# Attention probabilities: the high and low f16 halves are stored, transposed and consumed as two separate streams

A Trainium2 kernel in raw Bass, reviewed for correctness before it was run.

## The reference

~~~python
import numpy as np
import jax
import jax.numpy as jnp
def _softmax(x, axis=-1):
    return jax.nn.softmax(x, axis=axis)
def _gelu(x):
    return jax.nn.gelu(x, approximate=True)
def _silu(x):
    return jax.nn.silu(x)
def _sigmoid(x):
    return jax.nn.sigmoid(x)
def _layernorm(x, axis=-1, eps=1e-05):
    m = jnp.mean(x, axis=axis, keepdims=True)
    v = jnp.var(x, axis=axis, keepdims=True)
    return (x - m) / jnp.sqrt(v + eps)
def _scatter_add(tgt, idx, src, axis=0):
    return tgt.at[idx].add(src)
def _segment_sum(src, seg, n):
    return jax.ops.segment_sum(src, seg, n)
kernel_name = 'mk_recurrent_d1_jaxref_r4_57ef6a'
def setup_inputs(seed: int=0):
    np.random.seed(seed)
    _w = jnp.asarray
    def _L0_attn_setup():
        import jax, jax.numpy as jnp
        import numpy as np
        import math
        NUM_HEADS = 8
        EMB = 256
        HEAD_DIM = 128
        B, T = (1, 1024)
        def sinusoidal_pe(T, d, dtype=jnp.float32):
            pos = jnp.arange(T, dtype=dtype)[:, None]
            inv_freq = jnp.exp(-math.log(10000.0) * jnp.arange(0, d, 2, dtype=dtype) / d)
            ang = pos * inv_freq[None, :]
            pe = jnp.zeros((T, d), dtype=dtype)
            pe = pe.at[:, 0::2].set(jnp.sin(ang))
            pe = pe.at[:, 1::2].set(jnp.cos(ang))
            return pe
        key = jax.random.key(seed)
        ks = jax.random.split(key, 6)
        s = lambda fan_in: 1.0 / math.sqrt(fan_in)
        x = jax.random.normal(ks[0], (B, T, EMB), dtype=jnp.float32)
        Wq = jax.random.normal(ks[1], (EMB, NUM_HEADS * HEAD_DIM), dtype=jnp.float32) * s(EMB)
        bq = jax.random.normal(ks[2], (NUM_HEADS * HEAD_DIM,), dtype=jnp.float32) * s(EMB)
        Wkv = jax.random.normal(ks[3], (EMB, 2 * HEAD_DIM), dtype=jnp.float32) * s(EMB)
        bkv = jax.random.normal(ks[4], (2 * HEAD_DIM,), dtype=jnp.float32) * s(EMB)
        Wo = jax.random.normal(ks[5], (NUM_HEADS * HEAD_DIM, EMB), dtype=jnp.float32) * s(NUM_HEADS * HEAD_DIM)
        return {'x': x, 'Wq': Wq, 'bq': bq, 'Wkv': Wkv, 'bkv': bkv, 'Wo': Wo}
    _L0_attn_in = _L0_attn_setup()
    def _L0_ffn_setup():
        import jax, jax.numpy as jnp
        import numpy as np
        NEG_INF = -1e+30
        def _moe_forward(x, router_w, router_b, w1, b1, w2, b2, top_k=2):
            B, S, D = x.shape
            E = router_w.shape[1]
            logits = jnp.einsum('bsd,de->bse', x, router_w) + router_b
            top_vals, top_idx = jax.lax.top_k(logits, top_k)
            keep = jax.nn.one_hot(top_idx, E, dtype=logits.dtype).sum(-2) > 0
            sparse_logits = jnp.where(keep, logits, NEG_INF)
            gating = jax.nn.softmax(sparse_logits, axis=-1)
            xf = x.reshape(-1, D)
            gf = gating.reshape(-1, E)
            h = jax.nn.relu(jnp.einsum('td,edh->eth', xf, w1) + b1[:, None, :])
            y = jnp.einsum('eth,ehd->etd', h, w2) + b2[:, None, :]
            out = jnp.einsum('etd,te->td', y, gf)
            return out.reshape(B, S, D)
        key = jax.random.key(seed)
        ks = jax.random.split(key, 5)
        B, S, D, E, H = (2, 512, 256, 8, 1024)
        scale = 0.02
        return {'x': jax.random.normal(ks[0], (B, S, D), dtype=jnp.float32), 'router_w': jax.random.normal(ks[1], (D, E), dtype=jnp.float32) * scale, 'router_b': jnp.zeros((E,), dtype=jnp.float32), 'w1': jax.random.normal(ks[2], (E, D, H), dtype=jnp.float32) * scale, 'b1': jnp.zeros((E, H), dtype=jnp.float32), 'w2': jax.random.normal(ks[3], (E, H, D), dtype=jnp.float32) * scale, 'b2': jnp.zeros((E, D), dtype=jnp.float32)}
    _L0_ffn_in = _L0_ffn_setup()
    _d = {'L0_attn_x': _L0_attn_in['x'], 'L0_attn_Wq': _L0_attn_in['Wq'], 'L0_attn_bq': _L0_attn_in['bq'], 'L0_attn_Wkv': _L0_attn_in['Wkv'], 'L0_attn_bkv': _L0_attn_in['bkv'], 'L0_attn_Wo': _L0_attn_in['Wo'], 'L0_ffn_router_w': _L0_ffn_in['router_w'], 'L0_ffn_router_b': _L0_ffn_in['router_b'], 'L0_ffn_w1': _L0_ffn_in['w1'], 'L0_ffn_b1': _L0_ffn_in['b1'], 'L0_ffn_w2': _L0_ffn_in['w2'], 'L0_ffn_b2': _L0_ffn_in['b2']}
    _x0 = _d['L0_attn_x']
    _d['L0_attn_x'] = jax.random.normal(jax.random.fold_in(jax.random.key(seed), 1), (4, 1024, 256), dtype=_x0.dtype)
    del _x0
    return _d
def reference(L0_attn_x, L0_attn_Wq, L0_attn_bq, L0_attn_Wkv, L0_attn_bkv, L0_attn_Wo, L0_ffn_router_w, L0_ffn_router_b, L0_ffn_w1, L0_ffn_b1, L0_ffn_w2, L0_ffn_b2):
    def _L0_attn_ref(x, Wq, bq, Wkv, bkv, Wo):
        import jax, jax.numpy as jnp
        import numpy as np
        import math
        NUM_HEADS = 8
        EMB = 256
        HEAD_DIM = 128
        B, T = (1, 1024)
        def sinusoidal_pe(T, d, dtype=jnp.float32):
            pos = jnp.arange(T, dtype=dtype)[:, None]
            inv_freq = jnp.exp(-math.log(10000.0) * jnp.arange(0, d, 2, dtype=dtype) / d)
            ang = pos * inv_freq[None, :]
            pe = jnp.zeros((T, d), dtype=dtype)
            pe = pe.at[:, 0::2].set(jnp.sin(ang))
            pe = pe.at[:, 1::2].set(jnp.cos(ang))
            return pe
        Bsz, Tlen, E = x.shape
        q = (x @ Wq + bq).reshape(Bsz, Tlen, NUM_HEADS, HEAD_DIM)
        kv = x @ Wkv + bkv
        k, v = (kv[..., :HEAD_DIM], kv[..., HEAD_DIM:])
        q = jnp.transpose(q, (0, 2, 1, 3))
        pe = sinusoidal_pe(Tlen, HEAD_DIM, x.dtype)
        q = q + pe[None, None, :, :]
        k = k + pe[None, :, :]
        scale = 1.0 / math.sqrt(HEAD_DIM)
        scores = jnp.einsum('bhqd,bkd->bhqk', q, k) * scale
        causal = jnp.tril(jnp.ones((Tlen, Tlen), dtype=bool))
        scores = jnp.where(causal[None, None, :, :], scores, jnp.finfo(scores.dtype).min)
        probs = jax.nn.softmax(scores, axis=-1)
        attn = jnp.einsum('bhqk,bkd->bhqd', probs, v)
        out = jnp.transpose(attn, (0, 2, 1, 3)).reshape(Bsz, Tlen, NUM_HEADS * HEAD_DIM)
        return out @ Wo
    def _L0_ffn_ref(x, router_w, router_b, w1, b1, w2, b2):
        import jax, jax.numpy as jnp
        import numpy as np
        NEG_INF = -1e+30
        def _moe_forward(x, router_w, router_b, w1, b1, w2, b2, top_k=2):
            B, S, D = x.shape
            E = router_w.shape[1]
            logits = jnp.einsum('bsd,de->bse', x, router_w) + router_b
            top_vals, top_idx = jax.lax.top_k(logits, top_k)
            keep = jax.nn.one_hot(top_idx, E, dtype=logits.dtype).sum(-2) > 0
            sparse_logits = jnp.where(keep, logits, NEG_INF)
            gating = jax.nn.softmax(sparse_logits, axis=-1)
            xf = x.reshape(-1, D)
            gf = gating.reshape(-1, E)
            h = jax.nn.relu(jnp.einsum('td,edh->eth', xf, w1) + b1[:, None, :])
            y = jnp.einsum('eth,ehd->etd', h, w2) + b2[:, None, :]
            out = jnp.einsum('etd,te->td', y, gf)
            return out.reshape(B, S, D)
        return _moe_forward(x, router_w, router_b, w1, b1, w2, b2, top_k=2)
    x = L0_attn_x
    xn = _layernorm(x, axis=-1)
    s = _L0_attn_ref(xn, L0_attn_Wq, L0_attn_bq, L0_attn_Wkv, L0_attn_bkv, L0_attn_Wo)
    g = _silu(_L0_ffn_ref(xn, L0_ffn_router_w, L0_ffn_router_b, L0_ffn_w1, L0_ffn_b1, L0_ffn_w2, L0_ffn_b2))
    x = x + s * g
    return x
_drawn_inputs = setup_inputs
def setup_inputs(seed=0):
    import zlib
    import numpy as np
    out = dict(_drawn_inputs(seed))
    spreads = {'L0_ffn_router_b': (0.0, 0.8), 'L0_ffn_b1': (0.0, 0.8), 'L0_ffn_b2': (0.0, 0.8)}
    factors = {'L0_attn_Wq': 5.256,
     'L0_attn_bq': 8.0,
     'L0_attn_Wkv': 3.946,
     'L0_attn_bkv': 8.0,
     'L0_attn_Wo': 3.833,
     'L0_ffn_router_w': 4.453,
     'L0_ffn_w1': 5.74,
     'L0_ffn_w2': 4.607}
    for name, (base, spread) in spreads.items():
        noise = np.random.default_rng([zlib.crc32(name.encode()), seed]).standard_normal(out[name].shape)
        drawn = base * np.exp(spread * noise) if base else spread * noise
        out[name] = jnp.asarray(drawn.astype(out[name].dtype))
    for name, factor in factors.items():
        out[name] = (out[name] * factor).astype(out[name].dtype)
    return out
~~~

## The kernel before

This version passed the check below.

Parts that the change does not touch are left out, as marked.

~~~python
from contextlib import ExitStack
import numpy as np
import concourse.bass as bass
from concourse import mybir
F32, F16, BF16, I32, U32 = (mybir.dt.float32, mybir.dt.float16, mybir.dt.bfloat16, mybir.dt.int32,
                            mybir.dt.uint32)
ALU, ACT, AX = mybir.AluOpType, mybir.ActivationFunctionType, mybir.AxisListType
ds = bass.ds
P = 128
WS = 64.0
EPS = 1e-5
MASKED = -3.0e38
FAR = -3.0e38
HEADS, HD = 8, 128
BLK = 256
PASSES = ((0, 0), (0, 1), (1, 0))
C_ID, C_MASK, C_UP, C_E = 0, P, 2 * P, 3 * P
def constants(tokens, experts, seq):
    most = tokens // BLK
    pairs, units = tokens // P - 1, 2 * tokens // P + experts - 1
    q, k = np.arange(P)[:, None], np.arange(P)[None, :]
    c = np.concatenate([
# ... lines 23 to 50 left out
def build(nc, x, wq, bq, wkv, bkv, wo, rw, rb, w1, b1, w2, b2, cst, pe, out):
    NB_, T, D = x.shape
    N = NB_ * T
    NT = N // P
    E, _, H = w1.shape
    DC, HT = D // P, H // P
    QT = T // P
    MOST = N // BLK
    TWIN = N // P - 1
    UNITS = 2 * N // P + E - 1
    NBLK = UNITS - TWIN
    C_TH, C_BL = C_E + E, C_E + E + 2 * MOST
    C_FU = C_BL + UNITS
    C_LN, C_TK = C_FU + NBLK, C_FU + NBLK + P
    C_TRI = C_TK + NT
    TRI = (NT + 1) * E
    CW = C_TRI + NT * E // P * TRI
    SC = float(HD) ** -0.25
    SLOTS = UNITS * P
    W1, W2 = DC * H, HT * D
    WE = 2 * W1 + 2 * W2
    B_Q, B_K = E * HT, E * HT + HEADS
    PIECES = 8
    FIRST = 2 * PIECES
# ... lines 75 to 77 left out
    xp_d = nc.dram_tensor("xn_split", (N, 2 * D), F16, kind="Internal").ap()
    xp_v = xp_d.rearrange("(n p) d -> p n d", p=P)
    rows_d = nc.dram_tensor("expert_rows", (SLOTS, 2 * D), F16, kind="Internal").ap()
    y_d = nc.dram_tensor("expert_outputs", (SLOTS, D), F32, kind="Internal").ap()
    y_v = y_d.rearrange("(k p) d -> p k d", p=P)
    xT_d = nc.dram_tensor("xn_turned", (NB_ - 1, P, QT * 2 * DC * P), F16, kind="Internal").ap()
    kq_d = nc.dram_tensor("first_kq", (P, 4, 512), F32, kind="Internal").ap()
    wo_d = nc.dram_tensor("wo_split", (P, 2, HEADS, D), F16, kind="Internal").ap()
    def tensors(ctx):
        def pb(name, shape, dt):
            return ctx.enter_context(nc.psum_tensor(name, shape, dt))
        def sem(name):
            return ctx.enter_context(nc.semaphore(name))
# ... lines 91 to 130 left out
    wl = [whole.enter_context(nc.semaphore(f"w_loaded{i}")) for i in range(2)]
    ws_, wh_, wd_ = (whole.enter_context(nc.semaphore(s)) for s in ("w_scaled", "w_high", "w_done"))
    who_ = whole.enter_context(nc.semaphore("who_known"))
    own_ = whole.enter_context(nc.semaphore("owners_known"))
    wh0_ = whole.enter_context(nc.semaphore("first_w_high"))
    gx_ = [whole.enter_context(nc.semaphore(f"x_gathered{i}")) for i in range(4)]
    st_ = [whole.enter_context(nc.semaphore(f"x_kept{i}")) for i in range(4)]
    xs_ = whole.enter_context(nc.semaphore("xn_stored"))
    y_o = [whole.enter_context(nc.semaphore(f"y_stored{i}")) for i in range(3)]
    xk_ = whole.enter_context(nc.semaphore("xT_kept"))
    wk_ = whole.enter_context(nc.semaphore("wo_kept"))
    ld = [whole.enter_context(nc.semaphore(f"rows_in{i}")) for i in range(3)]
    pe_, kqs_, kql_, kqt_, kqa_, kqb_ = (whole.enter_context(nc.semaphore(s)) for s in (
        "positions_in", "kq_stored", "kq_loaded", "kq_positions", "kq_hi", "kq_lo"))
    eu_ = whole.enter_context(nc.semaphore("e_up"))
    AHEAD = 8
    WQ, WO = E * PIECES, E * PIECES + 4
    ALL = WO + 4
# ... lines 149 to 158 left out
    PLAIN = TWIN - (NBLK - TWIN)
    ORDER = list(range(PLAIN)) + [b for j in range(NBLK - TWIN) for b in (PLAIN + j, TWIN + j)]
# ... lines 161 to 163 left out
    FLOW = [m for n in range(NBLK) for m in units_of(n)]
# ... lines 165 to 205 left out
    def split(eng, p):
# ... lines 207 to 216 left out
        eng.wait_ge(wh_, p - FIRST + 1)
        eng.tensor_tensor(lo, full, hi, ALU.subtract).then_inc(wd_, 1)
    def raw_of(q):
        full = w_raw[q // PIECES][:, q % PIECES, :]
        return full.rearrange("p (g d) -> p g d", d=halves(q)[2]) if halves(q)[2] else full
    def first_low(eng, q):
        hi, lo, _ = halves(q)
        eng.wait_ge(wh0_, q + 1)
        eng.scalar_tensor_tensor(lo, raw_of(q), WS, hi, ALU.mult, ALU.subtract).then_inc(wd_, 1)
    def put_wo(eng, i):
        eng.dma_start(wo_d[:, :, 2 * i:2 * i + 2, :], wo_b[:, :, :, :]).then_inc(wk_, 16)
    with whole:
        front(nc, locals())
        attention(nc, locals())
GROUPS = ((7,), (6, 0), (5, 1), (4, 2), (3,))
BUF = (0, 1, 0, 1, 2)
BACK = (3, 3, 2, 2, 5)
PAIRS = (3, 0, 2, 1)
GROUP_OF = {u: (i, sum(w + 1 for w in g[:g.index(u)]) * P) for i, g in enumerate(GROUPS) for u in g}
TURNED_ORDER = (1, 3, 0, 2, 4)
GROUP_AT = {i: sum(2 * (u + 1) for g in TURNED_ORDER[:x] for u in GROUPS[g]) for x, i in enumerate(TURNED_ORDER)}
TURNED_AT = {u: GROUP_AT[i] + 2 * o // P for u, (i, o) in GROUP_OF.items()}
def landed(k):
    return 16 * (k // 4 + 1)
class Jobs:
    def __init__(self, heads):
        self.at, self.order, self.bank = {}, [], []
        for k in range(5 * heads):
            n, i = k // 5, k % 5
            b = n // HEADS
            job, bank = None, "J"
            if n == 0:
                job = (("Q", 1, 0), ("Q", 1, 1), ("V", 0, 0), ("V", 0, 1), ("Q", 2, 0))[i]
                bank = ("J", "O0", "O1", "J", "O0")[i]
            elif n == 1 and i < 3:
                job, bank = ("Q", 2 + (i + 1) // 2, (i + 1) % 2), "JSJ"[i]
            elif i in (0, 2) and n + 2 < heads:
# ... lines 254 to 260 left out
    def issued(self, k):
        return sum(1 for s in self.at if s < k)
    def turned(self, q):
        return sum(1 for p in range(q + 1) if self.order[p][0] != "V")
    def freed(self, q):
        return max((p + 1 for p in range(q) if self.bank[p] == self.bank[q]), default=0)
    def count(self, kind, m):
        return self.order.index((kind, m, 1)) + 1
def routing(v, ctx, sem, psU):
    T, QT, D, DC, E, NT, NBLK, UNITS, MOST, TWIN = (v[k] for k in ("T", "QT", "D", "DC", "E", "NT", "NBLK", "UNITS", "MOST", "TWIN"))
    SC, HT, PIECES, CW, C_TH, C_BL, C_FU, C_LN, C_TK, C_TRI, TRI = (v[k] for k in ("SC", "HT", "PIECES", "CW", "C_TH", "C_BL", "C_FU", "C_LN", "C_TK", "C_TRI", "TRI"))
# ... lines 272 to 276 left out
    COLS, PER, HALF = 2 * NT, 8, NT // 2
    CHUNKS, TWOS, LOADS = COLS // PER, NT // 2, 8
    BY_POOL = (0, 2, 4, 6)
    BY_DMA = (1, 3, 5, 7, 9, 11)
    BY_PE = tuple(p for p in range(TWOS) if p not in BY_DMA)
    OUT_DVE = (TWOS - 3, TWOS - 1)
    PARTS = NT * E // P
    ROWS = E * HT + HEADS + 2
# ... lines 285 to 352 left out
    def before(p, some):
        return sum(1 for i in range(p + 1) if i in some)
    def turned(p):
        return xTb_next[:, 2 * p:2 * p + 2] if p < QT // 2 else xT[:, 2 * p - QT:2 * p - QT + 2]
    def out_done(eng, p):
# ... lines 358 to 366 left out
    def on_tensor(eng):
        def turn(e):
            p = BY_PE[e]
            low_done(eng, p)
# ... lines 371 to 373 left out
            for t in range(2):
                for h in range(2):
                    for c in range(DC):
                        at = (4 * t + 2 * h + c) * P
                        mm = eng.transpose(bank[:, at:at + P], xp[:, 2 * p + t, h, c * P:(c + 1) * P], id16[:, :])
            mm.then_inc(s_t, 1)
        def logits(p):
            out_done(eng, p)
# ... lines 382 to 388 left out
            if p == TWOS - 1:
                mm.then_inc(s_lg, 1)
        def project(r):
            eng.wait_ge(s_ks, 6)
            j, k = r % 2, 0
            for a, b in PASSES:
                for c in range(DC):
# ... lines 396 to 398 left out
                    k += 1
            mm.then_inc(s_kp, 1)
        def counts():
            eng.wait_ge(s_one, 1)
            eng.wait_ge(s_pick, 1)
            for h in range(PARTS):
                mm = eng.matmul(psJ[:, h * P:(h + 1) * P], M16[:, h * P:(h + 1) * P], one16[:, :], start=True, stop=True)
            mm.then_inc(s_tot, 1)
            eng.wait_ge(s_tab, 4)
            eng.wait_ge(s_t16, 1)
            for h in range(PARTS):
                eng.matmul(psR, tot16[:, h * P:(h + 1) * P], tri16[:, h, :], start=(h == 0), stop=False)
            eng.matmul(psR[:, 0:NT * E], up16[:, :], M16[:, :], start=False, stop=True).then_inc(s_cnt, 1)
        def place(s):
            eng.wait_ge(s_oh, s + 1)
# ... lines 414 to 416 left out
            if s == CHUNKS - 1:
                mm.then_inc(s_sp, 1)
        eng.wait_ge(s_cc, 4)
        eng.wait_ge(s_rl, 1)
# ... lines 421 to 440 left out
    def on_scalar(eng):
        def high(p):
# ... lines 443 to 446 left out
            sl = slice(2 * p, 2 * p + 2)
            eng.activation(xp[:, sl, 0, :], x_all[:, sl, :], ACT.Copy).then_inc(s_xh, 1)
        def out(p):
            eng.wait_ge(s_t, BY_PE.index(p) + 1)
            eng.activation(turned(p).rearrange("p t h n -> p (t h n)"), turn_bank[BY_PE.index(p) % 4].bitcast(F16), ACT.Copy).then_inc(s_ea, 1)
        def root(k):
            sl = slice(k * HALF, (k + 1) * HALF)
            eng.wait_ge(s_var, k + 1)
            eng.activation(rs[:, 0, sl], mv[:, sl, 1], ACT.Sqrt, bias=eps[:, :]).then_inc(s_sd, 1)
        def weights(q):
            eng.wait_ge(s_w[q // 4], 16)
            eng.activation(halves(q)[0], v["raw_of"](q), ACT.Copy, scale=WS).then_inc(wh0_, 1)
        eng.dma_start(c_sb[:, 0:C_TRI], cst[:, 0:C_TRI]).then_inc(s_c, 16)
        for dst, src in ((rw_s[:, :, :], rw.rearrange("(c p) e -> p c e", p=P)),
# ... lines 461 to 463 left out
                         (brow[E * HT + HEADS:, :], bkv.rearrange("(h p) -> h p", p=P))):
            eng.dma_start(dst, src).then_inc(s_br, 16)
        eng.dma_start(c_sb[:, C_TRI:], cst[:, C_TRI:]).then_inc(s_ct, 16)
        eng.wait_ge(s_z, 1)
        eng.activation(ex[:, 2, 0:1], eps[:, :], ACT.Sqrt)
        eng.wait_ge(s_c, 16)
        for dst, src in ((id16[:, :], c_sb[:, 0:P]), (idb[:, :], c_sb[:, 0:P]), (maskb[:, :], c_sb[:, P:2 * P]),
                         (up16[:, :], c_sb[:, 2 * P:3 * P])):
            eng.activation(dst, src, ACT.Copy).then_inc(s_cc, 1)
        eng.wait_ge(s_br, 80)
        eng.activation(rw_p[:, 0], rw_s[:, :, :], ACT.Copy, scale=WS).then_inc(s_rh, 1)
        behind = {2: 0, 4: 2, 6: 4, 8: 6, 10: 8, 12: 10, 14: 12}
        root(0)
        high(0)
        root(1)
        for p in range(1, TWOS):
# ... lines 480 to 482 left out
            if p == 9:
                eng.wait_ge(s_b, 1)
                eng.activation(bias[:, 0:E * HT], psJ[:, 0:E * HT], ACT.Copy).then_inc(s_bz, 1)
                eng.activation(bias[:, E * HT:ROWS - 1], psJ[:, E * HT:ROWS - 1], ACT.Copy, scale=SC).then_inc(s_bz, 1)
                eng.activation(bias[:, ROWS - 1:], psJ[:, ROWS - 1:ROWS], ACT.Copy).then_inc(s_bz, 1)
        out(TWOS - 2)
        eng.wait_ge(s_ct, 16)
        for dst, src in ((tri16[:, :, :], c_sb[:, C_TRI:].rearrange("p (h t) -> p h t", t=TRI)),
                         (lane16[:, :, :], lanes.unsqueeze(2).to_broadcast([P, P, PER])),
                         (unit16[:, :, :], units.unsqueeze(2).to_broadcast([P, UNITS, PER])), (ids16[:, :], ids)):
            eng.activation(dst, src, ACT.Copy).then_inc(s_tab, 1)
        for q in range(PIECES):
            weights(q)
# ... lines 496 to 501 left out
        for r in range(4):
            eng.wait_ge(s_kp, r + 1)
            eng.activation(kq_f[:, r, :], flat[r], ACT.Copy, scale=SC / WS).then_inc(s_kc, 1)
        eng.wait_ge(s_kc, 4)
        eng.dma_start(kq_d, kq_f[:, :, :]).then_inc(kqs_, 16)
    def on_vector(eng):
# ... lines 508 to 540 left out
        def low(p):
            sl = slice(2 * p, 2 * p + 2)
            eng.wait_ge(s_xh, p + 1)
            eng.tensor_tensor(xp[:, sl, 1, :], x_all[:, sl, :], xp[:, sl, 0, :], ALU.subtract).then_inc(s_ld, 1)
        def out(p):
            eng.wait_ge(s_t, BY_PE.index(p) + 1)
            eng.tensor_copy(turned(p).rearrange("p t h n -> p (t h n)"), turn_bank[BY_PE.index(p) % 4].bitcast(F16)).then_inc(s_ed, 1)
        def wide_e(a):
            return a.unsqueeze(2).to_broadcast([P, NT, E])
        numbers = c_sb[:, 3 * P:3 * P + E].unsqueeze(1).to_broadcast([P, NT, E])
        cnt = psR[:, NT * E:(NT + 1) * E]
        def choose(i):
# ... lines 553 to 564 left out
            else:
                eng.tensor_tensor(M16[:, :].rearrange("p (n e) -> p n e", e=E), oh0[:, :, :], oh1[:, :, :],
                                  ALU.add).then_inc(s_pick, 1)
                eng.tensor_tensor(ex[:, 2, :], m_[1][:, :], m_[0][:, :], ALU.subtract).then_inc(s_diff, 1)
        def gates():
            eng.wait_ge(s_e, 1)
            link(eng.tensor_scalar(ex[:, 1, :], ex[:, 0, :], 1.0, None, ALU.add))
            link(eng.reciprocal(gate[:, 0, :], ex[:, 1, :]))
            step(eng.tensor_tensor(gate[:, 1, :], ex[:, 0, :], gate[:, 0, :], ALU.mult))
        def blocks():
            cm = cmpb[:, 0:2 * MOST * E].rearrange("p (j e k) -> p j e k", j=2, e=E)
            eng.wait_ge(s_cnt, 1)
# ... lines 577 to 636 left out
        eng.wait_ge(s_rh, 1)
        eng.scalar_tensor_tensor(rw_p[:, 1], rw_s[:, :, :], WS, rw_p[:, 0], ALU.mult, ALU.subtract).then_inc(s_rl, 1)
        normal(1)
        low(0)
# ... lines 641 to 667 left out
    def on_gpsimd(eng):
# ... lines 669 to 676 left out
        for i, (full, p) in enumerate(((wkv_f, wkv_p), (wq_f, wq_p))):
# ... lines 678 to 680 left out
            eng.wait_ge(s_ks, 3 * i + 2)
            eng.tensor_tensor(p[:, 1], full[:, :, :], p[:, 0], ALU.subtract).then_inc(s_ks, 1)
        eng.wait_ge(xs_, 64)
        eng.wait_ge(v["who_"], 1)
# ... lines 685 to 720 left out
def experts(v, ctx, sem, psU, psY):
# ... lines 722 to 725 left out
    FIRST = v["FIRST"]
# ... lines 727 to 729 left out
    KQ_AT = {NBLK - 10 + 2 * r: r for r in range(4)}
    R, U, PAIR = 2 * P, 6, HT // 2
# ... lines 732 to 773 left out
    def on_tensor(eng):
# ... lines 775 to 777 left out
        def up(n, g, k):
# ... lines 779 to 784 left out
            if g % 2 and k == 3 * DC - 1:
                mm.then_inc(up_, 1)
        def down(n, t, g, k):
            a, b = PASSES[k]
# ... lines 789 to 791 left out
            if t == len(units_of(n)) - 1 and g == HT - 1 and k == 2:
                mm.then_inc(dn_, 1)
        def rooms(n, g):
            if n < NBLK and g % 2 == 0 and PAIR * n + g // 2 >= U:
# ... lines 796 to 862 left out
    def on_vector(eng):
        def split(n, q):
# ... lines 865 to 871 left out
            eng.wait_ge(hh_, w + 1)
            eng.tensor_tensor(lo, full, hi, ALU.subtract).then_inc(hl_, 1)
        def rows(n):
            e = expert(eng, n)
# ... lines 876 to 887 left out
        for n in range(NBLK):
            for q in range(PAIR):
# ... lines 890 to 898 left out
                if q == 0 and n - 1 in KQ_AT:
                    r = KQ_AT[n - 1]
                    eng.wait_ge(kqa_, r + 1)
                    eng.scalar_tensor_tensor(kq(r)[0][:, 1], kq_t[:, :], kq(r)[1], kq(r)[0][:, 0], ALU.add, ALU.subtract).then_inc(kqb_, 1)
        rows(NBLK - 2)
        rows(NBLK - 1)
# ... lines 905 to 917 left out
def front(nc, v):
    with ExitStack() as ctx:
        def sem(name):
            return ctx.enter_context(nc.semaphore(name))
        psU = [ctx.enter_context(nc.psum_tensor(f"psU{i}", [P, 2, 2 * P], F32)) for i in range(6)]
        psY = [ctx.enter_context(nc.psum_tensor(f"psY{i}", [P, 2, 2 * P], F32)) for i in range(2)]
# ... lines 924 to 945 left out
def attention(nc, v):
    T, QT, D, DC, E, NT, NBLK, UNITS = (v[k] for k in ("T", "QT", "D", "DC", "E", "NT", "NBLK", "UNITS"))
# ... lines 948 to 950 left out
    NH = 4 * HEADS
    TILES = NT - QT
    LAST = 5 * NH
    jobs = Jobs(NH)
    B_V, X_PARTS = B_K + 1, 8
    seq = list(range(TILES, NT)) + list(range(TILES))
    turn_of = {c: s for s, c in enumerate(seq)}
    with ExitStack() as ctx:
        area = Arena(nc, v["early"].at)
        def pb(name, shape, dt):
            return ctx.enter_context(nc.psum_tensor("b_" + name, shape, dt))
        def sem(name):
            return ctx.enter_context(nc.semaphore("b_" + name))
# ... lines 964 to 972 left out
        Q = [v["Q0"]] + [sb(f"Q{i}", [P, 2, T], F16) for i in range(1, 3)]
        ph = [sb(f"ph{i}", [P, 2 * T], F16) for i in range(4)]
        yg = [sb(f"yg{i}", [P, 2, D], F32) for i in range(3)]
        fb = [sb(f"f{i}", [P, D], F32) for i in range(2)]
        thb = [sb(f"th{i}", [P, D], F32) for i in range(2)]
        Gb = [sb(f"G{i}", [P, D], F32) for i in range(2)]
        outs = [sb(f"outs{i}", [P, 2, HEADS, T], F16) for i in range(2)]
        pT = sb("pT", [P, QT * (QT + 1), P], F16)
        pr = [sb(f"pr{i}", [P, T], F32) for i in range(3)]
        nmax, rsum, rrec = (sb(s, [P, 8], F32) for s in ("nmax", "rsum", "rrec"))
        GD = sb("G_last", [P, QT, D], F32)
        assert area.at <= v["top_at"]
        over = Arena(nc, q_at)
        fin = over.take("b_x_last", [P, QT, D], F32)
        psS = [pb("psS0", [P, 2, 512], F32), pb("psS1", [P, 2, 512], F32), pb("psS2", [P, 1, 512], F32)]
        psO = [pb(f"psO{i}", [P, 512], F32) for i in range(2)]
        o_bank = [t[:, :].rearrange("p (g q) -> p g q", q=2 * P) for t in psO]
        psJ = pb("psJ", [P, 512], F32)
        row_bank = [psS[0][:, 0, :], psS[0][:, 1, :], psS[1][:, 0, :], psS[1][:, 1, :]]
        job_bank = {"J": psJ[:, :], "O0": psO[0][:, :], "O1": psO[1][:, :], "S": psS[2][:, 0, :]}
        (sc_, mx_, ex_, rc_, ha_, lo_, pv_, ah_, al_, jm_, jp_, jh_, jl_, om_, ob_, of_) = map(sem, (
            "scores", "maxima", "exponentials", "reciprocals", "p_hi", "p_lo",
            "values", "o_hi", "o_lo", "job_matmul", "job_pe", "job_hi", "job_lo", "o_rows", "bank_rows", "bank_out"))
        tp = [sem(f"turned{i}") for i in range(4)]
        xl = [sem(f"xT_in{i}") for i in range(2)]
        yl = [sem(f"y_in{i}") for i in range(3)]
        xq = [sem(f"x_in{i}") for i in range(3)]
        xo = [sem(f"x_out{i}") for i in range(3)]
        u0_, f_, th_, G_, ot_, oa_, xf_, fo_, fl_, wol = map(sem, (
            "f_first", "f_whole", "f_tanh", "f_gated", "o_gated", "o_added", "x_last_in", "last_out", "last_pair_out", "wo_in"))
        block = ctx.enter_context(nc.Block())
        def o_half(n, half, a):
            o = outs[n // HEADS % many][:, a, n % HEADS, :].rearrange("p (g q) -> p g q", q=2 * P)
            return o[:, 1:3, :] if half else o[:, 0:4:3, :]
        def wide(u):
            i, o = GROUP_OF[u]
            return i, o, (u + 1) * P
        @block.tensor
        def _(eng):
            def proj(out, lhs, rhs):
                k = 0
                for a, b in PASSES:
                    for c in range(DC):
                        mm = eng.matmul(out, lhs(a, c), rhs(b, c), start=(k == 0), stop=(k == 3 * DC - 1))
                        k += 1
                return mm
            def project(kind, m, j, bank):
                b = m // HEADS if kind == "Q" else m
# ... lines 1021 to 1031 left out
            def scores(n, i):
# ... lines 1033 to 1043 left out
                kb = kp[n // HEADS % many]
                for u in GROUPS[i]:
                    o = GROUP_OF[u][1]
                    w_all = (u + 1) * P
                    for lo in range(0, w_all, 512):
                        w = min(512, w_all - lo)
                        last = lo + w == w_all
                        dst = psS[BUF[i]][:, (o + lo) // 512, (o + lo) % 512:(o + lo) % 512 + w]
                        for kk, (a, c) in enumerate(PASSES):
                            mm = eng.matmul(dst, Q[n % 3][:, a, u * P:(u + 1) * P], kb[:, c, lo:lo + w],
                                            start=(kk == 0), stop=(kk == 2 and not last))
                        if last:
                            mm = eng.matmul(dst[:, w - P:w], idb[:, :], maskb[:, :], start=False, stop=True)
                mm.then_inc(sc_, 1)
            def values(n, s):
                g = PAIRS[s]
                if n and s % 2 == 0:
                    eng.wait_ge(al_, 2 * (n - 1) + s // 2 + 1)
                if n % HEADS == 0 and s == 0:
                    eng.wait_ge(jl_, jobs.order.index(("Q", 2, 0)) + 1 if n == 0 else jobs.count("V", n // HEADS))
                vb = vp[n // HEADS % many]
                for u in (2 * g, 2 * g + 1):
                    k = 5 * n + GROUP_OF[u][0]
                    eng.wait_ge(tp[k % 4], landed(k))
                u, dst = 2 * g, o_bank[s // 2][:, g // 2, :]
                both = dst.rearrange("p (t q) -> p t q", q=P)
                for j in range(u + 1):
                    for kk, (a, c) in enumerate(PASSES):
                        at = TURNED_AT[u] + c * (u + 1) + j
                        hop = TURNED_AT[u + 1] + c * (u + 2) + j - at
                        eng.matmul(both, vb[:, a, j, :], pT[:, at:at + hop + 1:hop, :], start=(j == 0 and kk == 0), stop=False)
                for kk, (a, c) in enumerate(PASSES):
                    mm = eng.matmul(dst[:, P:2 * P], vb[:, a, u + 1, :], pT[:, TURNED_AT[u + 1] + c * (u + 2) + u + 1, :],
                                    start=False, stop=(kk == 2))
                mm.then_inc(pv_, 1)
            def o_tile(c):
                t, b = c % QT, c // QT
                if c == 0:
                    eng.wait_ge(wol, 16)
                eng.wait_ge(al_, 2 * HEADS * (b + 1))
                if c:
                    eng.wait_ge(ot_, c)
                for h in range(HEADS):
                    for kk, (a, e) in enumerate(PASSES):
                        mm = eng.matmul(psJ[:, 0:D], outs[b % many][:, a, h, t * P:(t + 1) * P], wo_p[:, e, h, :],
                                        start=(h == 0 and kk == 0), stop=(h == HEADS - 1 and kk == 2))
                mm.then_inc(om_, 1)
            def rows_out(j, h0, h1):
                ob = outs[(NH // HEADS - 1) % many]
                for i in (2 * j, 2 * j + 1):
                    dst = row_bank[j][:, (i % 2) * D:(i % 2 + 1) * D]
                    for h in range(h0, h1):
                        for kk, (a, e) in enumerate(PASSES):
                            mm = eng.matmul(dst, ob[:, a, h, i * P:(i + 1) * P], wo_p[:, e, h, :],
                                            start=(i == 2 * j and h == 0 and kk == 0),
                                            stop=(i == 2 * j + 1 and h == HEADS - 1 and kk == 2))
                if h1 == HEADS:
                    mm.then_inc(ob_, 1)
            for n in range(NH):
                for i in range(5):
# ... lines 1104 to 1116 left out
                    if i == 4 and n > HEADS:
                        eng.wait_ge(jl_, jobs.issued(k + 1))
                        o_tile(n - HEADS - 1)
            eng.wait_ge(ex_, LAST - 2)
            eng.wait_ge(al_, 2 * (NH - 2))
            rows_out(0, 0, HEADS - 2)
            o_tile(TILES - 1)
            eng.wait_ge(ex_, LAST - 1)
            eng.wait_ge(al_, 2 * (NH - 1))
            rows_out(0, HEADS - 2, HEADS - 1)
# ... lines 1127 to 1140 left out
        def _(eng):
            def expo(k):
                eng.wait_ge(mx_, k + 1)
                if k >= 3:
                    eng.wait_ge(lo_, k - 2)
                for x, u in enumerate(GROUPS[k % 5]):
                    i, o, w = wide(u)
                    at = 2 * (k % 4) + x
                    a = eng.activation(pr[k % 3][:, o:o + w], psS[BUF[i]][:, :, :].rearrange("p a n -> p (a n)")[:, o:o + w], ACT.Exp,
                                       bias=nmax[:, at:at + 1], accum_out=rsum[:, at:at + 1])
                a.then_inc(ex_, 1)
# ... lines 1152 to 1156 left out
            def job_high(q):
                kind, m, j = jobs.order[q]
                bank = job_bank[jobs.bank[q]]
                if kind == "V":
                    eng.wait_ge(jm_, q + 1)
                    eng.activation(vp[m % many][:, 0, 4 * j:4 * j + 4, :], bank.rearrange("p (t n) -> p t n", n=P),
                                   ACT.Copy, scale=1.0 / WS).then_inc(jh_, 1)
                else:
                    dst, col = (kp[m % many], B_K) if kind == "K" else (Q[m % 3], B_Q + m % HEADS)
                    eng.wait_ge(jp_, jobs.turned(q))
                    eng.activation(dst[:, 0, j * 512:(j + 1) * 512], bank, ACT.Identity,
                                   bias=bias[:, col:col + 1]).then_inc(jh_, 1)
            def high(k):
                eng.wait_ge(rc_, k + 1)
                if k >= 4:
                    eng.wait_ge(tp[k % 4], landed(k - 4))
                for x, u in enumerate(GROUPS[k % 5]):
                    _, o, w = wide(u)
                    at = 2 * (k % 4) + x
                    a = eng.activation(ph[k % 4][:, 2 * o:2 * o + w], pr[k % 3][:, o:o + w], ACT.Copy, scale=rrec[:, at:at + 1])
                a.then_inc(ha_, 1)
            def weigh(c):
                s = turn_of[c]
                eng.wait_ge(yl[s % 3], 32 * (s // 3 + 1))
                if s >= 2:
                    eng.wait_ge(G_, s - 1)
                eng.activation(fb[s % 2][:, :], yg[s % 3][:, 0, :], ACT.Copy, scale=gate[:, 0, c:c + 1]).then_inc(u0_, 1)
            def next_x(b, part):
                if b >= 2 and part == 0:
                    eng.wait_ge(jm_, jobs.count("Q", HEADS * (b - 1) - 1))
                eng.dma_start(xTb[b % 2][:, part, :, :].rearrange("p h n -> p (h n)"),
                              xT_d[b - 1][:, part * 2 * DC * P:(part + 1) * 2 * DC * P]).then_inc(xl[b % 2], 16)
            def tanh(c):
                s = turn_of[c]
                eng.wait_ge(f_, s + 1)
                eng.activation(thb[s % 2][:, :], fb[s % 2][:, :], ACT.Tanh, scale=0.5).then_inc(th_, 1)
            for k in range(LAST + 2):
                n, i = k // 5, k % 5
                if k - 1 in jobs.at:
                    job_high(jobs.at[k - 1])
                if 1 <= k <= LAST:
                    high(k - 1)
                if k < LAST:
                    expo(k)
                    if n and i in (2, 4):
                        o_high(n - 1, i // 4)
                if k < LAST and i in (1, 3) and n % HEADS < 4 and n + HEADS < NH:
                    next_x(n // HEADS + 1, n % HEADS * 2 + i // 2)
                if k < LAST and n:
                    if i == 1:
                        weigh(seq[n - 1])
# ... lines 1208 to 1214 left out
        def _(eng):
# ... lines 1216 to 1230 left out
            def job_low(q):
# ... lines 1232 to 1234 left out
                if kind == "V":
                    sl = slice(4 * j, 4 * j + 4)
                    eng.scalar_tensor_tensor(vp[m % many][:, 1, sl, :], bank.rearrange("p (t n) -> p t n", n=P), 1.0 / WS,
                                             vp[m % many][:, 0, sl, :], ALU.mult, ALU.subtract).then_inc(jl_, 1)
                else:
                    dst, col = (kp[m % many], B_K) if kind == "K" else (Q[m % 3], B_Q + m % HEADS)
                    sl = slice(j * 512, (j + 1) * 512)
                    eng.scalar_tensor_tensor(dst[:, 1, sl], bank, bias[:, col:col + 1], dst[:, 0, sl],
                                             ALU.add, ALU.subtract).then_inc(jl_, 1)
            def reciprocals(k):
                eng.wait_ge(ex_, k + 1)
                at = slice(2 * (k % 4), 2 * (k % 4) + len(GROUPS[k % 5]))
                eng.reciprocal(rrec[:, at], rsum[:, at]).then_inc(rc_, 1)
            def low(k):
                eng.wait_ge(ha_, k + 1)
                for x, u in enumerate(GROUPS[k % 5]):
                    _, o, w = wide(u)
                    at = 2 * (k % 4) + x
                    a = eng.scalar_tensor_tensor(ph[k % 4][:, 2 * o + w:2 * o + 2 * w], pr[k % 3][:, o:o + w], rrec[:, at:at + 1],
                                                 ph[k % 4][:, 2 * o:2 * o + w], ALU.mult, ALU.subtract)
                a.then_inc(lo_, 1)
            def o_low(n, half):
                eng.wait_ge(ah_, 2 * n + half + 1)
                eng.scalar_tensor_tensor(o_half(n, half, 1), o_bank[half], bias[:, B_V:B_V + 1], o_half(n, half, 0),
                                         ALU.add, ALU.subtract).then_inc(al_, 1)
            def whole_f(c):
                s = turn_of[c]
                eng.wait_ge(u0_, s + 1)
                eng.scalar_tensor_tensor(fb[s % 2][:, :], yg[s % 3][:, 1, :], gate[:, 1, c:c + 1], fb[s % 2][:, :],
                                         ALU.mult, ALU.add).then_inc(f_, 1)
            def gated(c):
                s = turn_of[c]
                eng.wait_ge(th_, s + 1)
                if 2 <= c < TILES:
                    eng.wait_ge(oa_, c - 1)
                dst = Gb[c % 2][:, :] if c < TILES else GD[:, c - TILES, :]
                eng.scalar_tensor_tensor(dst, thb[s % 2][:, :], 1.0, fb[s % 2][:, :], ALU.add, ALU.mult).then_inc(G_, 1)
            def o_gated(c):
                g = Gb[c % 2][:, :]
                eng.wait_ge(G_, turn_of[c] + 1)
                eng.wait_ge(om_, c + 1)
                eng.scalar_tensor_tensor(g, psJ[:, 0:D], 0.5 / WS, g, ALU.mult, ALU.mult).then_inc(ot_, 1)
            for k in range(LAST + 2):
                n, i = k // 5, k % 5
                if i == 0 and n >= HEADS + 2:
                    o_gated(n - HEADS - 2)
                if k - 1 in jobs.at:
                    job_positions(jobs.at[k - 1])
                if 1 <= k <= LAST:
                    reciprocals(k - 1)
                if 6 <= k <= LAST and (k - 1) % 5 in (2, 4):
# ... lines 1286 to 1316 left out
        def _(eng):
# ... lines 1318 to 1324 left out
            def added(c):
                eng.wait_ge(ot_, c + 1)
                eng.wait_ge(xq[c % 3], 16 * (c // 3 + 1))
                eng.tensor_tensor(xr[c % 3][:, :], Gb[c % 2][:, :], xr[c % 3][:, :], ALU.add).then_inc(oa_, 1)
            for i, o in enumerate(v["y_o"]):
                eng.wait_ge(o, 16 * len(range(i, NBLK, 3)))
            for k in range(LAST + 3):
                n, i = k // 5, k % 5
                if i == 1 and n >= HEADS + 2:
                    added(n - HEADS - 2)
                if i == 3 and n < NH:
                    fetch(seq[n])
            added(TILES - 1)
            eng.wait_ge(xf_, 16)
            for s in range(3):
                j = PAIRS[s]
                eng.wait_ge(of_, s + 1)
                eng.tensor_tensor(fin[:, 2 * j:2 * j + 2, :], GD[:, 2 * j:2 * j + 2, :], fin[:, 2 * j:2 * j + 2, :],
                                  ALU.add).then_inc(fo_, 1)
        @block.sync
        def _(eng):
            def turn(k):
                i, n = k % 5, k // 5
                eng.wait_ge(lo_, k + 1)
                if n:
                    eng.wait_ge(pv_, 4 * (n - 1) + (1, 2, 3, 4, 4)[i])
                at, blocks = GROUP_AT[i], sum(2 * (u + 1) for u in GROUPS[i])
                eng.dma_start_transpose(pT[:, at:at + blocks, :], ph[k % 4][:, 0:blocks * P]).then_inc(tp[k % 4], 16)
            def stored(c):
                eng.wait_ge(oa_, c + 1)
                eng.dma_start(of[:, c, :], xr[c % 3][:, :]).then_inc(xo[c % 3], 16)
            def inputs(c):
                if c >= 3:
                    eng.wait_ge(xo[c % 3], 16 * (c // 3))
                eng.dma_start(xr[c % 3][:, :], xf[:, c, :]).then_inc(xq[c % 3], 16)
            eng.wait_ge(v["wk_"], 64)
            eng.dma_start(wo_p[:, :, :, :], v["wo_d"]).then_inc(wol, 16)
            for i, o in enumerate(v["y_o"]):
                eng.wait_ge(o, 16 * len(range(i, NBLK, 3)))
            for k in range(LAST + 2):
                n, i = k // 5, k % 5
                if k >= 2:
                    turn(k - 2)
                if i == 1 and n >= HEADS + 1:
                    inputs(n - HEADS - 1)
                if i == 3 and n >= HEADS + 2:
                    stored(n - HEADS - 2)
            eng.wait_ge(sc_, LAST)
            eng.dma_start(fin[:, :, :], xf[:, TILES:, :]).then_inc(xf_, 16)
            for c in (TILES - 2, TILES - 1):
                stored(c)
            for s in range(4):
                j = PAIRS[s]
                if s < 3:
                    eng.wait_ge(fo_, s + 1)
                else:
                    eng.wait_ge(fl_, 1)
                eng.dma_start(of[:, TILES + 2 * j:TILES + 2 * j + 2, :], fin[:, 2 * j:2 * j + 2, :]).then_inc(xf_, 16)
# ... lines 1383 to 1385 left out
_INS = ["L0_attn_x", "L0_attn_Wq", "L0_attn_bq", "L0_attn_Wkv", "L0_attn_bkv", "L0_attn_Wo", "L0_ffn_router_w",
        "L0_ffn_router_b", "L0_ffn_w1", "L0_ffn_b1", "L0_ffn_w2", "L0_ffn_b2"]
def kernel(**inputs):
    import concourse.bacc as _bacc
    from concourse.bass_utils import run_bass_kernel_spmd as _run
    nc = _bacc.Bacc("TRN2", target_bir_lowering=False, num_devices=1)
    arrays, args = {}, []
    def given(name, a):
        arrays[name] = a
        args.append(nc.dram_tensor(name, a.shape, mybir.dt.from_np(a.dtype), kind="ExternalInput").ap())
# ... lines 1396 to 1400 left out
    args.append(nc.dram_tensor("out", shape, F32, kind="ExternalOutput").ap())
# ... lines 1402 to 1405 left out
~~~

## The change

Each softmax step used to wait for both the high and the low f16 part of the probabilities before one DMA transpose moved them together. This version stores all high parts of a step first and all low parts after them in `ph`. It turns each half with its own DMA (`turn_hi`, `turn_lo`) under its own semaphores (`tph`, `tpl`), so the high transpose starts as soon as ScalarE is done. The value matmuls run the two passes over the high half first and the pass over the low half last, which hides the latency of the low half.

~~~diff
--- before.py
+++ after.py
@@ -233,10 +233,11 @@
 BACK = (3, 3, 2, 2, 5)
 PAIRS = (3, 0, 2, 1)
 GROUP_OF = {u: (i, sum(w + 1 for w in g[:g.index(u)]) * P) for i, g in enumerate(GROUPS) for u in g}
 TURNED_ORDER = (1, 3, 0, 2, 4)
-GROUP_AT = {i: sum(2 * (u + 1) for g in TURNED_ORDER[:x] for u in GROUPS[g]) for x, i in enumerate(TURNED_ORDER)}
-TURNED_AT = {u: GROUP_AT[i] + 2 * o // P for u, (i, o) in GROUP_OF.items()}
+BLOCKS = tuple(sum(u + 1 for u in g) for g in GROUPS)
+GROUP_AT = {i: sum(2 * BLOCKS[g] for g in TURNED_ORDER[:x]) for x, i in enumerate(TURNED_ORDER)}
+TURNED_AT = {(u, c): GROUP_AT[i] + c * BLOCKS[i] + o // P for u, (i, o) in GROUP_OF.items() for c in range(2)}
 def landed(k):
     return 16 * (k // 4 + 1)
 class Jobs:
     def __init__(self, heads):
@@ -992,9 +993,10 @@
         job_bank = {"J": psJ[:, :], "O0": psO[0][:, :], "O1": psO[1][:, :], "S": psS[2][:, 0, :]}
         (sc_, mx_, ex_, rc_, ha_, lo_, pv_, ah_, al_, jm_, jp_, jh_, jl_, om_, ob_, of_) = map(sem, (
             "scores", "maxima", "exponentials", "reciprocals", "p_hi", "p_lo",
             "values", "o_hi", "o_lo", "job_matmul", "job_pe", "job_hi", "job_lo", "o_rows", "bank_rows", "bank_out"))
-        tp = [sem(f"turned{i}") for i in range(4)]
+        tph = [sem(f"turned_hi{i}") for i in range(4)]
+        tpl = [sem(f"turned_lo{i}") for i in range(4)]
         xl = [sem(f"xT_in{i}") for i in range(2)]
         yl = [sem(f"y_in{i}") for i in range(3)]
         xq = [sem(f"x_in{i}") for i in range(3)]
         xo = [sem(f"x_out{i}") for i in range(3)]
@@ -1061,21 +1063,24 @@
                     eng.wait_ge(al_, 2 * (n - 1) + s // 2 + 1)
                 if n % HEADS == 0 and s == 0:
                     eng.wait_ge(jl_, jobs.order.index(("Q", 2, 0)) + 1 if n == 0 else jobs.count("V", n // HEADS))
                 vb = vp[n // HEADS % many]
-                for u in (2 * g, 2 * g + 1):
-                    k = 5 * n + GROUP_OF[u][0]
-                    eng.wait_ge(tp[k % 4], landed(k))
                 u, dst = 2 * g, o_bank[s // 2][:, g // 2, :]
+                steps = [5 * n + GROUP_OF[w][0] for w in (u, u + 1)]
                 both = dst.rearrange("p (t q) -> p t q", q=P)
-                for j in range(u + 1):
-                    for kk, (a, c) in enumerate(PASSES):
-                        at = TURNED_AT[u] + c * (u + 1) + j
-                        hop = TURNED_AT[u + 1] + c * (u + 2) + j - at
-                        eng.matmul(both, vb[:, a, j, :], pT[:, at:at + hop + 1:hop, :], start=(j == 0 and kk == 0), stop=False)
-                for kk, (a, c) in enumerate(PASSES):
-                    mm = eng.matmul(dst[:, P:2 * P], vb[:, a, u + 1, :], pT[:, TURNED_AT[u + 1] + c * (u + 2) + u + 1, :],
-                                    start=False, stop=(kk == 2))
+                for c, tp in enumerate((tph, tpl)):
+                    for k in steps:
+                        eng.wait_ge(tp[k % 4], landed(k))
+                    passes = [a for a, d in PASSES if d == c]
+                    at = TURNED_AT[u, c]
+                    hop = TURNED_AT[u + 1, c] - at
+                    for j in range(u + 1):
+                        for a in passes:
+                            eng.matmul(both, vb[:, a, j, :], pT[:, at + j:at + j + hop + 1:hop, :],
+                                       start=(c == 0 and j == 0 and a == 0), stop=False)
+                    for a in passes:
+                        mm = eng.matmul(dst[:, P:2 * P], vb[:, a, u + 1, :], pT[:, TURNED_AT[u + 1, c] + u + 1, :],
+                                        start=False, stop=(c == 1))
                 mm.then_inc(pv_, 1)
             def o_tile(c):
                 t, b = c % QT, c // QT
                 if c == 0:
@@ -1168,13 +1173,13 @@
                                    bias=bias[:, col:col + 1]).then_inc(jh_, 1)
             def high(k):
                 eng.wait_ge(rc_, k + 1)
                 if k >= 4:
-                    eng.wait_ge(tp[k % 4], landed(k - 4))
+                    eng.wait_ge(tph[k % 4], landed(k - 4))
                 for x, u in enumerate(GROUPS[k % 5]):
                     _, o, w = wide(u)
                     at = 2 * (k % 4) + x
-                    a = eng.activation(ph[k % 4][:, 2 * o:2 * o + w], pr[k % 3][:, o:o + w], ACT.Copy, scale=rrec[:, at:at + 1])
+                    a = eng.activation(ph[k % 4][:, o:o + w], pr[k % 3][:, o:o + w], ACT.Copy, scale=rrec[:, at:at + 1])
                 a.then_inc(ha_, 1)
             def weigh(c):
                 s = turn_of[c]
                 eng.wait_ge(yl[s % 3], 32 * (s // 3 + 1))
@@ -1246,13 +1251,16 @@
                 at = slice(2 * (k % 4), 2 * (k % 4) + len(GROUPS[k % 5]))
                 eng.reciprocal(rrec[:, at], rsum[:, at]).then_inc(rc_, 1)
             def low(k):
                 eng.wait_ge(ha_, k + 1)
+                if k >= 4:
+                    eng.wait_ge(tpl[k % 4], landed(k - 4))
+                first = BLOCKS[k % 5] * P
                 for x, u in enumerate(GROUPS[k % 5]):
                     _, o, w = wide(u)
                     at = 2 * (k % 4) + x
-                    a = eng.scalar_tensor_tensor(ph[k % 4][:, 2 * o + w:2 * o + 2 * w], pr[k % 3][:, o:o + w], rrec[:, at:at + 1],
-                                                 ph[k % 4][:, 2 * o:2 * o + w], ALU.mult, ALU.subtract)
+                    a = eng.scalar_tensor_tensor(ph[k % 4][:, first + o:first + o + w], pr[k % 3][:, o:o + w], rrec[:, at:at + 1],
+                                                 ph[k % 4][:, o:o + w], ALU.mult, ALU.subtract)
                 a.then_inc(lo_, 1)
             def o_low(n, half):
                 eng.wait_ge(ah_, 2 * n + half + 1)
                 eng.scalar_tensor_tensor(o_half(n, half, 1), o_bank[half], bias[:, B_V:B_V + 1], o_half(n, half, 0),
@@ -1342,15 +1350,20 @@
                 eng.tensor_tensor(fin[:, 2 * j:2 * j + 2, :], GD[:, 2 * j:2 * j + 2, :], fin[:, 2 * j:2 * j + 2, :],
                                   ALU.add).then_inc(fo_, 1)
         @block.sync
         def _(eng):
-            def turn(k):
+            def turn_hi(k):
                 i, n = k % 5, k // 5
-                eng.wait_ge(lo_, k + 1)
+                eng.wait_ge(ha_, k + 1)
                 if n:
                     eng.wait_ge(pv_, 4 * (n - 1) + (1, 2, 3, 4, 4)[i])
-                at, blocks = GROUP_AT[i], sum(2 * (u + 1) for u in GROUPS[i])
-                eng.dma_start_transpose(pT[:, at:at + blocks, :], ph[k % 4][:, 0:blocks * P]).then_inc(tp[k % 4], 16)
+                at, blocks = GROUP_AT[i], BLOCKS[i]
+                eng.dma_start_transpose(pT[:, at:at + blocks, :], ph[k % 4][:, 0:blocks * P]).then_inc(tph[k % 4], 16)
+            def turn_lo(k):
+                i = k % 5
+                eng.wait_ge(lo_, k + 1)
+                at, blocks = GROUP_AT[i] + BLOCKS[i], BLOCKS[i]
+                eng.dma_start_transpose(pT[:, at:at + blocks, :], ph[k % 4][:, blocks * P:2 * blocks * P]).then_inc(tpl[k % 4], 16)
             def stored(c):
                 eng.wait_ge(oa_, c + 1)
                 eng.dma_start(of[:, c, :], xr[c % 3][:, :]).then_inc(xo[c % 3], 16)
             def inputs(c):
@@ -1362,10 +1375,12 @@
             for i, o in enumerate(v["y_o"]):
                 eng.wait_ge(o, 16 * len(range(i, NBLK, 3)))
             for k in range(LAST + 2):
                 n, i = k // 5, k % 5
+                if 1 <= k <= LAST:
+                    turn_hi(k - 1)
                 if k >= 2:
-                    turn(k - 2)
+                    turn_lo(k - 2)
                 if i == 1 and n >= HEADS + 1:
                     inputs(n - HEADS - 1)
                 if i == 3 and n >= HEADS + 2:
                     stored(n - HEADS - 2)
~~~

## The check

The check is the build for the chip, then a run in the instruction-level simulator with its race detector on. The run must end, and the outputs must be finite and agree with the reference within bounds. The ways it can end:

A. it passes
B. a data race: two accesses to the same memory (SBUF, PSUM or DRAM) that nothing orders, a PSUM bank conflict among them
C. a semaphore race: a wait that different increments can meet, or an increment or clear that is not ordered with a wait and can change what the wait sees
D. deadlock or hang: instructions wait on each other for ever, whether the build finds the cycle, the simulator stops, or the run times out
E. NaN or inf turns up in an output or on the way
F. wrong values: finite, but they differ from the reference by more than the check allows
G. a read of memory that was never written or still holds another tile's data, or an access out of bounds
H. the build refuses the kernel: no space, an operand or instruction that the hardware rules do not allow, or a check of the builder such as low-precision accumulation
I. the chip stops the program with an error

## The review, before the run

**Index arithmetic.** `BLOCKS` is (8, 8, 8, 8, 4), and `GROUP_AT` gives groups 1, 3, 0, 2, 4 the starts 0, 16, 32, 48, 64, ending at 72 = QT·(QT+1).
- Pair (6,7): `at` is 0+8c, hop 32.
- Pair (0,1): 7+8c, hop 47.
- Pair (4,5): 16+8c, hop 32.
- Pair (2,3): 21 and 29, hops 43 and 39; the last block read is 71.

All hops are positive and in bounds. The DMA writes the same blocks. Safe.

**PSUM groups.** The only start is at `c == 0 and j == 0 and a == 0`, over all 256 columns. The only stop is on the last matmul. The same three products are summed in another order. Safe.

**Semaphore counts.** `tph[k % 4]` and `tpl[k % 4]` each gain 16 per use. `high(k)` waits for `tph` of k-4 and `low(k)` for `tpl` of k-4 before the next DMA on that semaphore can issue. `turn_hi` runs for 0..LAST-1, and so does `turn_lo`. Four more semaphores fit. Safe.

**`pT` reuse.** `turn_lo(k)` has no `pv_` wait, but it follows `turn_hi(k)` in the sync stream, which has it. Safe.

**Deadlock.** `low(k)` now needs `turn_lo(k-4)`, which sits behind `turn_hi(k-3)` and its `pv_` wait. Those value matmuls belong to the previous head, and the scores ahead of them need exponentials and job results of earlier steps. No cycle found.

**WAR between `high(k)` and `low(k-4)`, which reads the high half.** `turn_hi` no longer waits on `lo_`, so `tph` does not cover it. `expo(k)` precedes `high(k)` on ScalarE and waits `lo_ >= k - 2`, so `low(k-4)` has finished. Closed.

**`ph` across steps of different group size.** This place deserves the least trust. The old layout was guarded by one semaphore for the whole buffer. The new guards assume that the high region of one use never meets the low region of the previous use. The boundary is `first = BLOCKS[k % 5] * P`: column 1024 for groups 0–3 but 512 for group 4. Buffers rotate by 4 and groups by 5, so one buffer holds steps with different boundaries.

- Group 0 then group 4: `low(k+4)` writes 512..1023, the old high area. It waits `ha_` for `high(k+4)`, which waited for `tph` of k. Ordered.
- Group 4 then group 3: take steps 4 and 8, both in `ph[0]`. `turn_lo(4)` reads `ph[0][:, 512:1024]`. `high(8)` writes columns 0..639 (u=4) and 640..1023 (u=2). It waits only `eng.wait_ge(tph[k % 4], landed(k - 4))`, which is `turn_hi(4)`. The low transpose is a later DMA with another semaphore.

Other chains that might order it:
- `expo(8)` waits `lo_ >= 6`. That proves `low(4)` wrote its data, not that the DMA read it.
- - `reciprocals(8)` comes from a DVE that has seen at most `tpl` of step 2, through `low(6)`.
- `low(8)` does wait for `tpl` of step 4, but it runs after `high(8)`.
- PE waits for `tpl` of step 4 in `values(0, 3)`. That helps only if this call stands before `scores(1, 3)` on PE. The lines are not shown. ScalarE takes `o_high(n - 1, i // 4)` at i = 2 and 4, which suggests `values(n-1, 3)` comes with or after step i = 3 or 4.
- Sync order is no substitute. The Trainium skill's page "DMA: Bandwidth & Descriptors" says that a DMA's completion semaphore is the ordering an author has, and queue order is not.

So an ACT write to `ph` and the low transpose's read look unordered at every head boundary, n ≥ 1. In time the DMA probably finishes about three steps earlier, so values would likely come out right. A race detector that follows ordering would still report it.

**Numerics and uninitialised reads.** Every column that a transpose reads is written by that step's `high` or `low`. Safe.

A 0.17, B 0.74, C 0.02, D 0.03, E 0.005, F 0.015, G 0.01, H 0.01, I 0.00

Forecast: B

## The result

The version failed with a data race.

~~~text
RaceCondition: Single-core race (core 0)
WRITE(b_ph0_22687) without proper synchronization with prior op READ(b_ph0_22687) that updates b_turned_lo0 to 32, but this WRITE only waited on b_turned_lo0 >= 16. The prior op is SDMA packets on HWDGE queue of SP (qSPDynamicHW) engines 0,1,2,3,4,5,6,7,8,9,10,11,12,13,14,15 (#174 on engine 0).
Prior Instruction I-32341 :  SP DmaTransposeAnt wait:S[b_p_lo]>=5 out=[dt.float16@b_pT_22702_set+8704:[[9216, 128], [128, 4], [1, 128]]] in=[dt.float16@b_ph0_22687_set+512:[[2048, 128], [1, 512]]] tile_src_rows=16 tile_src_cols=128  update:S[b_turned_lo0]+=16
Current Instruction I-28520 : ACT Activation wait:S[b_turned_hi0]>=32 out=[dt.float16@b_ph0_22687_set:[[2048, 128], [1, 640]]] in=[dt.float32@b_pr2_22705_set:[[1024, 128], [1, 640]], 0, dt.float32@b_rrec_22708_set:[[8, 128], [1, 1]], 0] func=ActivationFunctionType.Copy 
~~~

## The repair

A later version passed the same check. Against the failing version:

~~~diff
--- before.py
+++ after.py
@@ -1248,19 +1248,19 @@
                                              ALU.add, ALU.subtract).then_inc(jl_, 1)
             def reciprocals(k):
                 eng.wait_ge(ex_, k + 1)
                 at = slice(2 * (k % 4), 2 * (k % 4) + len(GROUPS[k % 5]))
                 eng.reciprocal(rrec[:, at], rsum[:, at]).then_inc(rc_, 1)
             def low(k):
                 eng.wait_ge(ha_, k + 1)
                 if k >= 4:
                     eng.wait_ge(tpl[k % 4], landed(k - 4))
-                first = BLOCKS[k % 5] * P
+                first = T
                 for x, u in enumerate(GROUPS[k % 5]):
                     _, o, w = wide(u)
                     at = 2 * (k % 4) + x
                     a = eng.scalar_tensor_tensor(ph[k % 4][:, first + o:first + o + w], pr[k % 3][:, o:o + w], rrec[:, at:at + 1],
                                                  ph[k % 4][:, o:o + w], ALU.mult, ALU.subtract)
                 a.then_inc(lo_, 1)
             def o_low(n, half):
                 eng.wait_ge(ah_, 2 * n + half + 1)
                 eng.scalar_tensor_tensor(o_half(n, half, 1), o_bank[half], bias[:, B_V:B_V + 1], o_half(n, half, 0),
@@ -1356,19 +1356,19 @@
                 eng.wait_ge(ha_, k + 1)
                 if n:
                     eng.wait_ge(pv_, 4 * (n - 1) + (1, 2, 3, 4, 4)[i])
                 at, blocks = GROUP_AT[i], BLOCKS[i]
                 eng.dma_start_transpose(pT[:, at:at + blocks, :], ph[k % 4][:, 0:blocks * P]).then_inc(tph[k % 4], 16)
             def turn_lo(k):
                 i = k % 5
                 eng.wait_ge(lo_, k + 1)
                 at, blocks = GROUP_AT[i] + BLOCKS[i], BLOCKS[i]
-                eng.dma_start_transpose(pT[:, at:at + blocks, :], ph[k % 4][:, blocks * P:2 * blocks * P]).then_inc(tpl[k % 4], 16)
+                eng.dma_start_transpose(pT[:, at:at + blocks, :], ph[k % 4][:, T:T + blocks * P]).then_inc(tpl[k % 4], 16)
             def stored(c):
                 eng.wait_ge(oa_, c + 1)
                 eng.dma_start(of[:, c, :], xr[c % 3][:, :]).then_inc(xo[c % 3], 16)
             def inputs(c):
                 if c >= 3:
                     eng.wait_ge(xo[c % 3], 16 * (c // 3))
                 eng.dma_start(xr[c % 3][:, :], xf[:, c, :]).then_inc(xq[c % 3], 16)
             eng.wait_ge(v["wk_"], 64)
             eng.dma_start(wo_p[:, :, :, :], v["wo_d"]).then_inc(wol, 16)
~~~

## Which parts matter

Each of these was run through the same check:

- only the part of the repair at lines 1257 to 1257 (from `first = BLOCKS[k % 5] * P`) of the failing version: failed with a data race, as before
- only the part of the repair at lines 1365 to 1365 (from `eng.dma_start_transpose(pT[:, at:at + blocks, :], ph[k % 4][:, blocks `) of the failing version: passed the check

## Why

The fault is that the border between the high and low regions of `ph` depends on the step's group, while `high` waits for the high transpose's semaphore and not for the low transpose's.

In `low`, the line `first = BLOCKS[k % 5] * P` puts the low half at column 1024 for groups 0 to 3 and at column 512 for group 4. `turn_lo` reads it back with `ph[k % 4][:, blocks * P:2 * blocks * P]`. There are four buffers and five groups, so group 4 at step k is followed in the same buffer by group 3 at step k + 4. The high half of group 3 covers columns 0 to 1023, which includes the low half of group 4.

Of the two transposes of step k - 4, `high(k)` waits only for the high one, with `eng.wait_ge(tph[k % 4], landed(k - 4))`. Before the change, one transpose moved both halves and one semaphore released the whole buffer. Now `tph` releases only what `turn_hi` read.

The message fits step 4 followed by step 8.
- **The read:** it waits for `S[b_p_lo]>=5`, which is `lo_ >= k + 1` for step 4. Its input starts at column 512 and is 512 wide. Its output offset 8704 is block 68, which is `GROUP_AT[4] + BLOCKS[4]` = 64 + 4. It raises `b_turned_lo0` to 32, which is `landed(4)`.
- **The write:** it waits for `b_turned_hi0` >= 32 and writes 640 columns from 0, which is u = 4 of group 3, so it belongs to `high(8)`.
- **The overlap:** the two share columns 512 to 639. The u = 2 write of the same step would take 640 to 1023.

The checker credits ScalarE with only `b_turned_lo0 >= 16`. That is the level `low(4)` waited for, and ScalarE learns of it through `lo_`. The `lo_` wait in `expo(8)` proves that the DVE wrote the low half, not that the DMA read it. `low(8)` does wait for 32, but it comes after `high(8)` through `ha_`.

The repair fixes the border at `T` = 1024. High halves then always lie in columns 0 to 1023 and low halves in 1024 to 2047. `tph` and `tpl` therefore guard disjoint memory, and no wait has to be added. DVE's read of the high half in `low(k)` stays covered by `wait_ge(lo_, k - 2)` in `expo`, four steps on.

The partial runs separate the two lines.
- **`first = T` alone** failed with a data race as before. The DMA still reads columns 512 to 1023 for group 4.
- **The `turn_lo` slice alone** passed, so this line removes the race.

By the code, however, the slice alone is not a correct kernel. `low` would still write group 4's low half at 512. The transpose would read 1024 to 1535, which hold the low half left by group 0 four steps earlier. Query tile 3 would then get another tile's rounding residues in the (0, 1) pass. Residues are what f16 rounding leaves over, so the error should be small, and the check evidently allowed it.

The other line therefore has no part in curing the race, but it puts the right data where the DMA now reads. The two together are a real cure.

An alternative, not run, is to make `high(k)` wait on `tpl[k % 4]` as well. That could give back some of the overlap the change was after.

The evidence does not settle how large the error of the one-line repair is, nor whether the unordered accesses ever met in time.

## On a chip

It could do harm: if the low transpose of a group 4 step is late, ScalarE overwrites its source, and the new high probabilities take the place of small residues in `pT`, giving silently wrong outputs. The code shows no ordering, and the Trainium skill's page "DMA: Bandwidth & Descriptors" makes the completion semaphore the ordering an author has. How often timing would let it happen is not shown.

## The review in hindsight

The review was right. The deciding step was to compare the region border over successive uses of one buffer: "Buffers rotate by 4 and groups by 5, so one buffer holds steps with different boundaries." It then named steps 4 and 8 in `ph[0]`, the read of columns 512 to 1023 and the write of 0 to 639, and these are the two instructions in the message.

It also tried the other chains that might have ordered the pair. It rejected the `lo_` wait for the right reason: that wait proves the write of the low half and not the DMA's read of it. The one chain it left open was PE's wait in `values(0, 3)`, which rests on lines that are left out. The message closes it, since ScalarE had only `b_turned_lo0 >= 16`.

## What to carry to other kernels

When one semaphore over a whole buffer is split into one per region, check that the regions keep the same borders in every use of that buffer. If the layout varies with the step, list each pair of successive uses of one slot and intersect the new writes with every read the old use still has in flight. Prefer fixed borders, so that each semaphore guards the same bytes each time. A passing check does not show that every line of a repair is needed or sufficient: here moving only the reader passed, although by the code it then read residues of another step.
